# A change to a kernel

A Trainium2 kernel in Tile. Each change is traced through the code before it is run; then its result is given, and at the end why.

## The inputs

From the reference program:

~~~python
kernel_name = 'mk_conv_preact_d2_conv_nhwc128_61e03d'
~~~

The reference program's inputs, by name, type and shape:

~~~text
x: float32 [32, 56, 56, 128]
L0_conv_rpb_table: float32 [169, 4]
L0_conv_w_qkv: float32 [384, 128]
L0_conv_w_proj: float32 [128, 128]
L0_conv_b_proj: float32 [128]
L1_conv_w0: float32 [128, 128, 32]
L1_conv_w1: float32 [128, 128, 32]
L1_conv_W1: float32 [128, 512]
L1_conv_b1: float32 [512]
L1_conv_W2: float32 [512, 128]
L1_conv_b2: float32 [128]
~~~

## The kernel

This version passes the check below. Parts that the changes do not touch are left out, as marked.

~~~python
from contextlib import ExitStack
from itertools import count
import numpy as np
import concourse.bass as bass
import concourse.tile as tile
from concourse import mybir
from concourse._compat import with_exitstack
from concourse.masks import make_identity
F32 = mybir.dt.float32
AF = mybir.ActivationFunctionType
ALU = mybir.AluOpType
AX = mybir.AxisListType
P = 128
S = 56
C = 128
WS = 7
SS = 3
NH = 4
HD = C // NH
WT = WS * WS
NWR = S // WS
RT = WS * S
NT = S * S
NM = 32
FF = 512
NF = FF // P
TC = 2 * S
NCH = NT // TC
NG = NT // (8 * S)
GT = 8 * S
NL = 4 * S
JP = 64
HB = 512
HALVES = (slice(0, P // 2), slice(P // 2, P))
LINE = (slice(0, S), slice(JP, JP + S))
SQRT_S = float(np.sqrt(float(S)))
QS = HD ** (-0.5)
FF_GROUPS = (HB, HB, HB, HB, HB, 320, 256)
FF_AT = (8, 9, 10, 12, 13, 14, 15)
KB = 32
CONV_BEGIN = NWR + 3
TURNED_BY_PE = 2 * NWR
@with_exitstack
def swin_fourier_kernel(
    ctx: ExitStack,
    tc: tile.TileContext,
    x: bass.AP,
# ... lines 48 to 57 left out
    shift_mask: bass.AP,
    group_avg: bass.AP,
    dct: bass.AP,
    idct_w: bass.AP,
    idct_h: bass.AP,
    out: bass.AP,
):
    nc = tc.nc
    NB = x.shape[0]
    const = ctx.enter_context(tc.tile_pool(name="const", bufs=1))
    big = ctx.enter_context(tc.tile_pool(name="big", bufs=1))
    work = ctx.enter_context(tc.tile_pool(name="work", bufs=2))
    small = ctx.enter_context(tc.tile_pool(name="small", bufs=2))
    psum = ctx.enter_context(tc.tile_pool(name="psum", bufs=2, space=bass.MemoryType.PSUM))
    dram = ctx.enter_context(tc.tile_pool(name="dram", bufs=2, space=bass.MemoryType.DRAM))
    def bank(tag, bufs):
        return psum.tile([P, HB], F32, tag=tag, name=tag, bufs=bufs)
    turns = count()
    attn_banks = [bank(f"pa{i}", 1) for i in range(4)]
    for t in attn_banks:
        nc.vector.memset(t, 0.0)
    def attn_bank():
        return attn_banks[next(turns) % 4]
    conv_turns = count()
    conv_banks = [bank(f"pc{i}", 1) for i in range(4)]
    def conv_bank():
        return conv_banks[next(conv_turns) % 4]
    def chunks_of(t, b, n0, n1):
        tok = t[b].rearrange("h w c -> (h w) c")
        wrap = (S - SS) // 2
        def rows(a, e, t0):
            part = tok[t0 : t0 + (e - a) * TC].rearrange("(n r p) c -> r p n c", r=2, p=S)
            for r, ps in enumerate(LINE):
                yield a, e, ps, part[r]
        if n0 < wrap:
            e = min(n1, wrap)
            yield from rows(n0, e, SS * S + n0 * TC)
        if n0 <= wrap < n1:
            yield wrap, wrap + 1, LINE[0], t[b, S - 1].unsqueeze(1)
            yield wrap, wrap + 1, LINE[1], t[b, 0].unsqueeze(1)
        if n1 > wrap + 1:
            a = max(n0, wrap + 1)
            yield from rows(a, n1, (2 * a + SS) % S * S)
    def halved(dst, lhsT, rhs, start=True, stop=True):
        for p in range(0, dst.shape[0], P // 2):
            ps = slice(p, min(p + P // 2, dst.shape[0]))
            nc.tensor.matmul(dst[ps], lhsT=lhsT[:, ps], rhs=rhs, start=start, stop=stop)
    def load_tokens(im, i):
        n0, n1 = WS * i // 2, WS * (i + 1) // 2
        t = xr_sb[i % 2]
        for a, e, p, src in chunks_of(x, im.b, n0, n1):
            nc.sync.dma_start(t[p, a - n0 : e - n0], src)
        im.xr[i] = t
    def add_bias(im, i):
        n = WS * (i + 1) // 2 - WS * i // 2
        piece = im.xr[i][:, :n]
        nc.gpsimd.tensor_tensor(
            piece, piece, bproj.unsqueeze(1).to_broadcast([P, n, C]), ALU.add
        )
    HW = S // 2
    y_of = [big.tile([P, NM * S + JP - S], F32, tag=f"y{k}", name=f"y{k}") for k in range(2)]
    def load_quarter(b, k, u):
        if b > 1:
            t = work.tile([P, HW, KB], F32, tag="xin", name="xin", bufs=1)
        else:
            t = y_of[k][:, : S * KB].rearrange("p (w c) -> p w c", w=S)
            t = t[:, u * HW : (u + 1) * HW]
        rows = slice(k * (S - KB), k * (S - KB) + KB)
        for cb in range(C // KB):
            cs = slice(cb * KB, (cb + 1) * KB)
            queue = nc.scalar if b == 0 and cb % 2 else nc.sync
            queue.dma_start(t[cs], x[b, rows, u * HW : (u + 1) * HW, cs])
        return t
    xins = {}
    for k in range(2):
        for u in range(2):
            xins[0, k, u] = load_quarter(0, k, u)
    x1 = big.tile([P, NCH, C], F32, tag="x1", name="x1")
    xr_sb = [big.tile([P, 4, C], F32, tag=f"xr{i}", name=f"xr{i}") for i in range(2)]
    oT_sb = [big.tile([P, 2 * RT + JP - S], F32, tag=f"oT{i}", name=f"oT{i}") for i in range(2)]
    for t in xr_sb:
        nc.gpsimd.memset(t, 0.0)
    for t in oT_sb:
        nc.gpsimd.memset(t[:, 2 * RT :], 0.0)
    for t in y_of:
        nc.gpsimd.memset(t[:, NM * S :], 0.0)
    valid = const.tile([P, 1], F32, tag="valid", name="valid")
    nc.gpsimd.memset(valid, 0.0)
    for ps in LINE:
        nc.gpsimd.memset(valid[ps], 1.0)
    FIRST = ("wqkv", "bproj")
    def const_load(shape, src, name):
        t = const.tile(shape, F32, tag=name, name=name)
        (nc.scalar if name in FIRST else nc.sync).dma_start(t, src)
        return t
    wqkv = const_load([P, 3 * C], w_qkv_t, "wqkv")
    wproj = const_load([P, C], w_proj_t, "wproj")
    bproj = const_load([P, C], b_proj.partition_broadcast(P), "bproj")
    rpb = work.tile([P, 4, C], F32, tag="zT", name="rpb").rearrange("p n c -> p (n c)")
    rpb = rpb[:, : NH * WT].rearrange("p (h y x) -> p h y x", h=NH, y=WS)
    nc.vector.memset(rpb, 0.0)
    span = 2 * WS - 1
    with nc.allow_non_contiguous_dma(reason="relative position bias, once"):
        cols = work.tile([P, 4, C], F32, tag="zT", name="rpb_cols").rearrange("p n c -> p (n c)")
        cols = cols[:WS, : NH * span * WS].rearrange("p (h y x) -> p h y x", h=NH, y=span)
        for ix in range(WS):
            src = bass.AP(
                rpb_rev.tensor, rpb_rev.offset + WS - 1 - ix, [[span, NH * span], [1, WS]]
            )
            nc.gpsimd.dma_start(
                cols[ix : ix + 1].rearrange("p h y x -> p (h y) x"), src.unsqueeze(0)
            )
        for iy in range(WS):
            nc.gpsimd.dma_start(
                rpb[iy * WS : (iy + 1) * WS], cols[:, :, WS - 1 - iy : span - iy]
            )
    nc.gpsimd.dma_start(rpb[JP : JP + WT], rpb[0:WT])
    mask_sb = work.tile([P, 4, C], F32, tag="res", name="mask").rearrange("p n c -> p (n c)")
    mask_sb = mask_sb[:, : 4 * WT].rearrange("p (r k j) -> p r k j", r=2, k=2)
    nc.vector.memset(mask_sb, 0.0)
    for hh in range(2):
        rows = slice(hh * JP, hh * JP + WT)
        for k, src in enumerate((shift_mask[:, 0, 0:WT], shift_mask[:, 2, JP : JP + WT])):
            nc.gpsimd.dma_start(mask_sb[rows, :, k], src.rearrange("r p j -> p r j"))
    NP = NWR // 2
    bm = const.tile([P, 2, 2, NP, 2, WT], F32, tag="bm", name="bm")
    nc.gpsimd.memset(bm, 0.0)
    rpb_f = rpb.rearrange("p (t u) y x -> p t u (y x)", u=2)
    def bias_and_mask(engine, r, t, half):
        rows = slice(half * JP, half * JP + WT)
        for k, p0, p1 in ((0, 0, NP - half), (1, NP - half, NP)):
            for p in range(p0, p1):
                engine.tensor_tensor(
                    bm[rows, r, t, p],
                    rpb_f[rows, t],
                    mask_sb[rows, r, k].unsqueeze(1).to_broadcast([WT, 2, WT]),
                    ALU.add,
                )
    with nc.allow_non_contiguous_dma(reason="constant, once"):
        every = group_avg.rearrange("p (g c) -> p g c", c=4)[:, :, 0]
        gavg = const_load([P, C // 4], every, "gavg")
    dct_w = const.tile([P, NM, 2], F32, tag="dct_w", name="dct_w")
    dct_h = const.tile([P, NM, 2], F32, tag="dct_h", name="dct_h")
    dct_k = dct.rearrange("p (k q) -> p k q", q=2)
    for ps in LINE:
        r = ps.start
        nc.sync.dma_start(dct_w[ps], dct_k[:S])
        nc.sync.dma_start(dct_h[r : r + S - SS], dct_k[SS:S])
        nc.sync.dma_start(dct_h[r + S - SS : r + S], dct_k[:SS])
    idctw = const.tile([P, 2 * S], F32, tag="idctw", name="idctw")
    idcth = const.tile([P, S, 2], F32, tag="idcth", name="idcth")
    nc.gpsimd.memset(idctw, 0.0)
    nc.gpsimd.memset(idcth, 0.0)
    def back_weights(li):
        with nc.allow_non_contiguous_dma(reason="constant, once"):
            for blk in range(4 * li, 4 * li + 4):
                ls = slice(blk * NM // 2, (blk + 1) * NM // 2)
                modes = slice(blk // 2 * NM + blk % 2, (blk // 2 + 1) * NM, 2)
                nc.sync.dma_start(idctw[ls], idct_w[modes, li * 2 * S : (li + 1) * 2 * S])
                src = idct_h.rearrange("p (h r) -> p h r", r=4)[modes, :, 2 * li : 2 * li + 2]
                nc.sync.dma_start(idcth[ls, : S - SS], src[:, SS:])
                nc.sync.dma_start(idcth[ls, S - SS :], src[:, :SS])
    w1sb = const.tile([P, NM, C], F32, tag="w1sb", name="w1sb")
    w0sb = const.tile([P, NM, C], F32, tag="w0sb", name="w0sb")
    def mix_weights(k):
        dst, src = ((w1sb, w1), (w0sb, w0))[k // 4]
        m = slice(k % 4 * NM // 4, (k % 4 + 1) * NM // 4)
        nc.sync.dma_start(dst[:, m], src[:, m])
    wff1 = const.tile([P, FF], F32, tag="wff1", name="wff1")
    b1sb = const.tile([P, NF], F32, tag="b1sb", name="b1sb")
    wff2 = const.tile([P, NF, C], F32, tag="wff2", name="wff2")
    b2sb = const.tile([P, C], F32, tag="b2sb", name="b2sb")
    b2half = const.tile([P, JP], F32, tag="b2half", name="b2half")
    def ff_weights():
        nc.sync.dma_start(wff1, W1)
        nc.sync.dma_start(b1sb, b1.rearrange("(f p) -> p f", p=P))
        nc.sync.dma_start(wff2, W2.rearrange("(f p) o -> p f o", p=P))
        nc.sync.dma_start(b2sb, b2.partition_broadcast(P))
        for hs in HALVES:
            nc.sync.dma_start(b2half[hs], b2[hs].partition_broadcast(JP))
    mhalf = const.tile([P, 1], F32, tag="mhalf", name="mhalf")
    nc.gpsimd.memset(mhalf, -0.5)
    gmean = const.tile([P, JP], F32, tag="gmean", name="gmean")
    nc.gpsimd.memset(gmean, 0.0)
    for ps in LINE:
        nc.gpsimd.memset(gmean[ps], 1.0 / (4 * NT))
    ident = work.tile([P, HB], F32, tag="hid", name="ident", bufs=NF)[:, :P]
    make_identity(nc, ident)
    k_sb = big.tile([P, 2, NWR, WT], F32, tag="k", name="k")
    heads = const.tile([P, 2], F32, tag="heads", name="heads")
    nc.vector.memset(heads, 0.0)
    for h in range(NH):
        nc.vector.memset(heads[h * HD : (h + 1) * HD, h % 2 : h % 2 + 1], 1.0)
    q_sb = big.tile([P, RT + JP - WT], F32, tag="q", name="q")
    nc.gpsimd.memset(q_sb, 0.0)
    v_sb = [big.tile([P, NP, C], F32, tag=f"v{i}", name=f"v{i}") for i in range(3)]
    AT = NH * NP * WT
    a_ends = [big.tile([P, AT + JP - WT], F32, tag=f"a{i}", name=f"a{i}") for i in range(2)]
    a_sb = [t[:, :AT].rearrange("p (t w j) -> p t w j", t=NH, w=NP) for t in a_ends]
    for t in a_ends:
        nc.gpsimd.memset(t[:, AT:], 0.0)
    def attn_buffer(r):
        return a_sb[r % 3 if r < TURNED_BY_PE + 2 else r % 2]
    blocks = [
        big.tile([P, 2, NH * NP, KB], F32, tag=f"blocks{i}", name=f"blocks{i}") for i in range(2)
    ]
    for t in blocks:
        nc.gpsimd.memset(t, 0.0)
    class Image:
        pass
    def image_begin(b):
        im = Image()
        im.b = b
        im.half, im.xw, im.xr, im.eT = {}, {}, {}, {}
        return im
    ROWS = (KB, KB + SS)
    def turn_quarter(im, k, u):
        slot = WS * ROWS[k]
        if u == 0:
            im.half[k] = big.tile(
                [P, NWR * WS * ROWS[1] + JP - WT], F32, tag="xw", name="xw", bufs=3
            )
            nc.vector.memset(im.half[k][:, NWR * slot : NWR * slot + JP - WT], 0.0)
        slots = im.half[k][:, : NWR * slot].rearrange("p (j h s) -> p s j h", j=NWR, s=WS)
        slots = slots[:, :, :, :KB]
        xin = xins.pop((im.b, k, u)).rearrange("p (m s) c -> p s m c", s=WS)
        m0, m1 = u * NP, (u + 1) * NP
        nc.vector.transpose(slots[:, : WS - SS, m0:m1], xin[:, SS:])
        if u == 0:
            nc.vector.transpose(slots[:, WS - SS :, NWR - 1], xin[:, :SS, 0])
            nc.vector.transpose(slots[:, WS - SS :, : NP - 1], xin[:, :SS, 1:])
        else:
            nc.vector.transpose(slots[:, WS - SS :, m0 - 1 : m1 - 1], xin[:, :SS])
        im.first = (SS * WS, WS * WS)
        windows = im.half[k][:, : NWR * slot].rearrange("p (j t) -> p j t", j=NWR)
        for i in range(NP):
            t0 = im.first[k] + i * WT
            im.xw[NP * k + i] = windows[:, :, t0 : t0 + WT]
    def copy_wrap(im, copy):
        a, b = (
            t[:, : NWR * WS * n].rearrange("p (j h s) -> p j h s", j=NWR, s=WS)
            for t, n in zip((im.half[0], im.half[1]), ROWS)
        )
        copy(b[:, :, KB:], a[:, :, :SS])
    def row_stats(im, i):
        if i == 0:
            im.st = small.tile([P, NWR, 6], F32, tag="st0", name="st0", bufs=2)
        nc.vector.bn_stats(im.st[:, i], im.xw[i])
    stat = const.tile([P, C // 4], F32, tag="stat", name="stat")
    nc.vector.memset(stat, 0.0)
    def image_norm(im):
        GR = C // 16
        def average(out, src):
            sums = small.tile([P, GR], F32, tag="gsums", name="gsums", bufs=2)
            nc.vector.tensor_reduce(
                sums, src.rearrange("p (g c) -> p g c", c=4), axis=AX.X, op=ALU.add
            )
            nc.vector.tensor_scalar(
                out.rearrange("p (g c) -> p g c", c=4),
                sums.unsqueeze(2).to_broadcast([P, GR, 4]),
                0.25,
                None,
                ALU.mult,
            )
        nc.vector.bn_aggr(stat[:, 0:2], im.st)
        turned = small.tile([P, 32], F32, tag="turned", name="turned", bufs=1)
        nc.vector.transpose(turned, stat)
        mean = small.tile([P, 2, 32], F32, tag="gmeans", name="gmeans", bufs=1)
# ... lines 326 to 330 left out
        back = small.tile([P, 2, 32], F32, tag="back", name="back", bufs=2)
# ... lines 332 to 335 left out
        im.mean = small.tile([P, 1], F32, tag="mean0", name="mean0")
        nc.vector.tensor_scalar(im.mean, gm, -1.0, None, ALU.mult)
        ve = small.tile([P, 1], F32, tag="ve", name="ve")
# ... lines 339 to 341 left out
        rstd = small.tile([P, 1], F32, tag="rstd0", name="rstd0")
        nc.gpsimd.tensor_tensor(rstd, ve, mhalf, ALU.pow)
        im.w = work.tile([P, 3 * C], F32, tag="wn", name="wn")
        im.bias = small.tile([P, 5], F32, tag="bqkv", name="bqkv")
        yield
        nb = small.tile([P, 1], F32, tag="nb0", name="nb0")
# ... lines 348 to 351 left out
        yield
        pb = attn_bank()
        halved(pb[:, 0:1], wqkv[:, 2 * C :], nb)
        nc.vector.tensor_copy(im.bias[:, 2:3], pb[:, 0:1])
        yield
    def product_of(im, i, part):
        p = attn_bank()
        w = im.w[:, part * C : (part + 1) * C]
        halved(p[:, :RT].rearrange("p (j t) -> p j t", t=WT), w, im.xw[i])
        if i == 0:
            halved(p[:, RT : RT + 1], w, im.mean)
        return p
    def attn_q(im, i):
        pq = product_of(im, i, 0)
        if i == 0:
            nc.scalar.mul(im.bias[:, 0:1], pq[:, RT : RT + 1], QS)
        nc.scalar.activation(
            q_sb[:, :RT], pq[:, :RT], AF.Identity, bias=im.bias[:, 0:1], scale=QS
        )
    def attn_k(im, i):
        pk = product_of(im, i, 1)
        if i == 0:
            for u in range(2):
                nc.scalar.mul(
                    im.bias[:, 3 + u : 4 + u], pk[:, RT : RT + 1], heads[:, u : u + 1]
                )
        for u in range(2):
            nc.scalar.activation(
                k_sb[:, u],
                pk[:, :RT].rearrange("p (w j) -> p w j", j=WT),
                AF.Identity,
                bias=im.bias[:, 3 + u : 4 + u],
                scale=heads[:, u : u + 1],
            )
    def attn_v(im, i, r):
        pv = attn_bank()
        for w in range(NWR):
            t0 = w * WS * ROWS[i // NP] + im.first[i // NP] + i % NP * WT
            nc.tensor.matmul(
                pv[HALVES[w % 2], w // 2 * C : (w // 2 + 1) * C],
                lhsT=im.half[i // NP][:, t0 : t0 + JP],
                rhs=im.w[:, 2 * C : 3 * C],
                start=True,
                stop=True,
            )
        nc.scalar.copy(v_sb[r % 3].rearrange("j p c -> j (p c)"), pv)
    def attn_scores(im, i, r):
        q, a = q_sb, attn_buffer(r)
        ps = [attn_bank(), attn_bank()]
        for pr in range(NP):
            for hp in range(2):
# ... lines 403 to 419 left out
    def attn_max(r):
        a3 = attn_buffer(r).rearrange("p t w j -> p (t w) j")
        mx = small.tile([P, 2 * NWR], F32, tag="mx", name="mx")
        nc.vector.tensor_reduce(mx, a3, axis=AX.X, op=ALU.max)
        nc.gpsimd.tensor_tensor(
            a3, a3, mx.unsqueeze(2).to_broadcast([P, 2 * NWR, WT]), ALU.subtract
        )
    def attn_exp(r):
        a2 = attn_buffer(r).rearrange("p t w j -> p (t w j)")
        nc.scalar.activation(a2, a2, AF.Exp)
    def attn_recip(r):
        a3 = attn_buffer(r).rearrange("p t w j -> p (t w) j")
        sm = small.tile([P, 2 * NWR], F32, tag="sm", name="sm")
        nc.vector.tensor_reduce(sm, a3, axis=AX.X, op=ALU.add)
        rs = small.tile([P, 2 * NWR], F32, tag="rs", name="rs")
        nc.vector.reciprocal(rs, sm)
        return rs
# ... lines 437 to 448 left out
        for to, src, k, kb in halves:
# ... lines 450 to 456 left out
    def attn_transpose(im, i, r):
        eT = work.tile([P, NH * NP, JP], F32, tag="eT", name="eT")
# ... lines 459 to 477 left out
        im.eT[i] = eT
    def attn_values(im, i, r, both=False):
# ... lines 480 to 483 left out
        HALF = RT // 2
# ... lines 485 to 520 left out
    def attn_project(im, i):
        if i == 0:
            im.scr = dram.tile([S, S, C], F32, tag="scr", name="scr", bufs=2)
        oT = im.oT
        n0, n1 = WS * i // 2, WS * (i + 1) // 2
        base = i // 2 * WS
# ... lines 527 to 545 left out
        for r, ps in enumerate(LINE):
            nc.sync.dma_start(dst[r], piece[ps])
    def attn_sums(im, i):
        n0, n1 = WS * i // 2, WS * (i + 1) // 2
        piece = x1[:, n0:n1]
        if i == 0:
            im.part = small.tile([P, 4, 2, C // 4], F32, tag="part", name="part", bufs=1)
            im.tot = small.tile([P, 2, C // 4], F32, tag="tot", name="tot")
        nc.vector.tensor_reduce(
            im.part[:, i % 4, 0],
            piece.rearrange("p n (g c) -> p g n c", c=4),
            axis=AX.XY,
            op=ALU.add,
        )
    def attn_squares(im, i):
        n0, n1 = WS * i // 2, WS * (i + 1) // 2
        piece = x1[:, n0:n1]
        im.sq = im.xr.pop(i)[:, : n1 - n0]
        if NWR * im.b + i < CONV_BEGIN:
            im.sq = work.tile([P, HB], F32, tag="hid", name="sq", bufs=NF)
            im.sq = im.sq.rearrange("p (n c) -> p n c", c=C)[:, : n1 - n0]
            nc.gpsimd.tensor_tensor(im.sq, piece, piece, ALU.mult)
        else:
            nc.scalar.activation(im.sq, piece, AF.Square, scale=valid)
    def sum_squares(im, i):
        nc.vector.tensor_reduce(
            im.part[:, i % 4, 1],
            im.sq.rearrange("p n (g c) -> p g n c", c=4),
            axis=AX.XY,
            op=ALU.add,
        )
    def add_sums(im, i):
        if i:
            nc.gpsimd.tensor_tensor(
                im.tot, im.part[:, 0] if i == 1 else im.tot, im.part[:, i % 4], ALU.add
            )
    def fourier_stats(im):
# ... lines 583 to 589 left out
        own = small.tile([P, 2, C // 4], F32, tag="own", name="own", bufs=1)
# ... lines 591 to 598 left out
        ms = small.tile([P, 2], F32, tag="ms", name="ms")
        nc.vector.tensor_reduce(ms, own, axis=AX.X, op=ALU.add)
        yield
        nvar = small.tile([P, 1], F32, tag="nm2", name="nm2")
# ... lines 603 to 610 left out
        ve = small.tile([P, 1], F32, tag="ve1", name="ve1")
        nc.gpsimd.tensor_scalar(ve, nvar, -1.0, 1e-5, ALU.mult, ALU.add)
        rstd = small.tile([P, 1], F32, tag="rstd1", name="rstd1")
        nc.gpsimd.tensor_tensor(rstd, ve, mhalf, ALU.pow)
        im.rstd = rstd
        yield
        shift = small.tile([P, 1], F32, tag="shift", name="shift")
# ... lines 618 to 620 left out
        im.shift = shift
        yield
    CH = 7
# ... lines 624 to 629 left out
        py = [conv_bank(), conv_bank()]
# ... lines 631 to 644 left out
        im.py[width, h] = py
    def turn_modes(im, width, h, r):
        p = im.py[width, h][r]
        t = work.tile([P, 4, C], F32, tag="z", name="modes", bufs=4)
        t = t.rearrange("p k c -> p (k c)")[:, : 2 * CH * KB]
        nc.vector.transpose(t, p[:, : 2 * CH * KB])
        im.modes.setdefault((width, h), []).append(t)
    def scale_modes(im, width, h, r):
        y = y_of[width][:, : NM * S].rearrange("p (k h n r) -> p h r n k", k=NM, h=2, r=2)[:, h]
        t = im.modes[width, h][r]
        nc.scalar.mul(y[:, r], t.rearrange("p (n k) -> p n k", k=NM), im.rstd)
    def shift_modes(im, width):
        y = y_of[width][:, :S]
        nc.scalar.activation(y, y, AF.Identity, bias=im.shift)
    def load_columns(im, h):
        t = work.tile([P, 2 * CH, C], F32, tag="htok", name="htok", bufs=1)
        src = im.scr.rearrange("h (n r) c -> r h n c", r=2)
        for r, ps in enumerate(LINE):
            nc.sync.dma_start(t[ps], src[r, :, 2 * CH * h : 2 * CH * (h + 1)])
        im.cols[h] = t
    def mix(im, width, g):
        wmix = w0sb if width else w1sb
        y = y_of[width]
        if g == 0:
            im.zscr[width] = dram.tile([S, 2, NM // 2, C], F32, tag="zscr", name="zscr", bufs=3)
# ... lines 670 to 680 left out
        z = work.tile([P, 4, C], F32, tag="z", name="z", bufs=4)
# ... lines 682 to 686 left out
    LINES = [(l, min(16, S - l)) for l in range(0, S, 16)]
    def load_modes(im, width, g):
        l0, n = LINES[g]
        zT = work.tile([P, 4, C], F32, tag="zT", name="zT", bufs=2)
        nc.sync.dma_start(
            zT[:, : n // 4],
            im.zscr[width][l0 : l0 + n].rearrange("(m r) u k c -> (r u k) m c", r=4),
        )
        im.zT[width, g] = zT
    def modes_back(im, width, g):
        if not width and g == 0:
            im.xf = big.tile([P, S, S], F32, tag="xf", name="xf", bufs=2)
# ... lines 699 to 713 left out
        im.px[width, g] = px
# ... lines 715 to 728 left out
    def ff_in(im, g):
        t0, n = sum(FF_GROUPS[:g]), FF_GROUPS[g]
# ... lines 731 to 733 left out
        res = work.tile([P, 4, C], F32, tag="res", name="res")
# ... lines 735 to 740 left out
        im.res = res
        im.hid = []
        for f in range(NF):
            ph = conv_bank()
            halved(ph[:, :n], wff1[:, f * P : (f + 1) * P], xff[:, t0 : t0 + n])
            hf = work.tile([P, HB], F32, tag="hid", name="hid", bufs=NF)
            nc.scalar.activation(hf[:, :n], ph[:, :n], AF.Relu, bias=b1sb[:, f : f + 1])
            im.hid.append(hf)
    def ff_bias(im, g):
        k, last = FF_GROUPS[g] // P, FF_GROUPS[g] % P
        nc.gpsimd.tensor_tensor(
            im.res[:, :k],
            im.res[:, :k],
            b2sb.unsqueeze(1).to_broadcast([P, k, C]),
            ALU.add,
        )
        if last:
            part = im.res[:, k, :JP]
            nc.gpsimd.tensor_tensor(part, part, b2half, ALU.add)
    def ff_out(im, g):
        t0, n = sum(FF_GROUPS[:g]), FF_GROUPS[g]
# ... lines 762 to 816 left out
    images = {}
    def row(r):
        return (images[r // NWR], r % NWR) if 0 <= r < NB * NWR else (None, 0)
    def fourier(cycle):
        b, c = divmod(cycle - CONV_BEGIN, NWR)
        return [(images[b - k], c + k * NWR) for k in (1, 0) if 0 <= b - k < NB]
    def back_groups(c):
        if c in (5, 6, 7):
            return [(c == 7, (c + 1) % 2 * 2 + j) for j in range(2)]
        return [(True, c // 2 - 3)] if c in (10, 12) else []
    def load_back(cycle):
        for im, c in fourier(cycle):
            for width, g in back_groups(c):
                load_modes(im, width, g)
    def start_stats(im):
        im.stats = fourier_stats(im)
        im.cols, im.zT, im.zscr = {}, {}, {}
        im.py, im.modes, im.px = {}, {}, {}
        next(im.stats)
    def load_first(cycle):
        for im, c in fourier(cycle):
            if c == 0:
                load_columns(im, 0)
    def divide(cycle):
        if row(cycle - 1)[0]:
            attn_divide(cycle - 1, attn_recip(cycle - 1))
    def turn(cycle):
        im, i = row(cycle - 2)
        if im:
            attn_transpose(im, i, cycle - 2)
    def next_tokens(cycle):
        im, i = row(cycle - 2)
        if im:
            load_tokens(im, i)
    def tokens_bias(cycle):
        im, i = row(cycle - 3)
        if im:
            add_bias(im, i)
    def halves_first(cycle):
        begins = [im for im, c in fourier(cycle) if c == 0]
        last, j = row(cycle - 4)
        if cycle % NWR == NWR - 1:
            norm_step(cycle)
        tokens_bias(cycle)
        im, i = row(cycle)
        behind_short = im and i == NWR - 1
        if behind_short:
            attn_q(im, i)
            attn_exp(cycle - 1)
        if cycle == CONV_BEGIN or (cycle - 1) % NWR not in EARLY:
            divide(cycle)
        if last and cycle > CONV_BEGIN:
            attn_sums(last, j)
        next_quarter(cycle)
        if im:
            if not behind_short:
                attn_q(im, i)
            attn_k(im, i)
            if i == NWR - 2:
                wrap_rows(cycle)
        late = im and i in LATE_SQUARES
        if last and cycle > CONV_BEGIN and not late:
            attn_squares(last, j)
            sum_squares(last, j)
        if not late:
            next_tokens(cycle)
        if cycle % NWR == 0:
            norm_step(cycle)
        for im, c in fourier(cycle):
            if c in FF_AT:
                ff_in(im, FF_AT.index(c))
        for im in begins:
            start_stats(im)
    def behind_max(cycle):
        if cycle % NWR == NWR - 1:
            norm_step(cycle)
        turn(cycle)
        for im, c in fourier(cycle):
            if c == 0:
                next(im.stats, None)
            if c in FF_AT:
                ff_bias(im, FF_AT.index(c))
        last, j = row(cycle - 4)
        if last and j < NWR - 1:
            add_sums(last, j)
        next_groups(cycle)
    def has_ff(cycle):
        return any(c in FF_AT for _, c in fourier(cycle))
    def half_columns(cycle, rest=False):
        for im, c in fourier(cycle):
            if rest and c != 3:
                continue
            if c == 3:
                for g in range(2):
                    mix(im, False, g + 2 * rest)
            elif c in (4, 5):
                for g in (2 * c - 8, 2 * c - 7):
                    mix(im, True, g)
    def quarters(cycle):
        def back():
            for im, c in fourier(cycle):
                for width, g in back_groups(c):
                    modes_back(im, width, g)
                    if c < 8:
                        fetch_back(im, width, g)
        if not has_ff(cycle):
            back()
        im, i = row(cycle)
        if im:
            attn_scores(im, i, cycle)
        if has_ff(cycle):
            back()
    def eighths(cycle):
        im, i = row(cycle - 3)
        if im:
            attn_values(im, i, cycle - 3, cycle % NWR in VALUES_BY_ACT)
            if row(cycle)[0] and cycle % NWR in LATE_SQUARES:
                attn_squares(*row(cycle - 4))
        for im, c in fourier(cycle):
            if c == 0:
                for h in range(2):
                    transform(im, True, h)
                    for r in range(2):
                        turn_modes(im, True, h, r)
                next(im.stats)
            if c == 1:
                for r in range(2):
                    scale_modes(im, True, 1, r)
                shift_modes(im, True)
            if c in (1, 2):
                transform(im, False, c - 1)
                if c == 1:
                    load_columns(im, 1)
    def last_fetch(cycle):
        for im, c in fourier(cycle):
            if c > 8:
                for width, g in back_groups(c):
                    fetch_back(im, width, g)
    def columns_turn(cycle, r):
        for im, c in fourier(cycle):
            if c in (1, 2):
                turn_modes(im, False, c - 1, r)
    def scale_first(cycle, r):
        for im, c in fourier(cycle):
            if c == 0 and r == 0:
                for k in range(2):
                    scale_modes(im, True, 0, k)
            elif c in (1, 2):
                scale_modes(im, False, c - 1, r)
                if (c, r) == (2, 1):
                    shift_modes(im, False)
    def norm_step(cycle):
        b = (cycle + 1) // NWR
        if b < NB:
            im = images[b]
            if not hasattr(im, "norm"):
                im.norm = image_norm(im)
            next(im.norm)
# ... lines 975 to 990 left out
    def next_quarter(cycle):
        b, quarter, late, _ = next_steps(cycle)
        if quarter:
            turn_quarter(images[b], *quarter)
        if late and (b, *late) not in xins:
            xins[(b, *late)] = load_quarter(b, *late)
    def wrap_rows(cycle):
        b = next_steps(cycle)[0]
        if b < NB:
            copy_wrap(images[b], nc.scalar.copy)
    def next_groups(cycle):
        b, _, late, rows = next_steps(cycle)
        if late:
            turn_quarter(images[b], *late)
        for j in rows:
            row_stats(images[b], j)
    def last_out(cycle):
        for im, c in fourier(cycle):
            if c in FF_AT:
                ff_out(im, FF_AT.index(c))
    EARLY = (0, 3, 4, 5, 7)
    VALUES_BY_ACT = (3, 6, 7)
    LATE_SQUARES = (6, 7)
    def halves_last(cycle):
        im, i = row(cycle)
        if im:
            attn_v(im, i, cycle)
        scale_first(cycle, 0)
        if has_ff(cycle):
            half_columns(cycle)
        half_columns(cycle, True)
        load_back(cycle + 1)
        next_begin(cycle)
        if cycle % NWR == NWR - 1:
            norm_step(cycle)
        if row(cycle)[0] and cycle % NWR != NWR - 2:
            attn_exp(cycle)
        scale_first(cycle, 1)
        if row(cycle)[0] and cycle % NWR in EARLY:
            divide(cycle + 1)
        im, j = row(cycle - 3)
        if im:
            last_out(cycle)
            attn_project(im, j)
    def next_begin(cycle):
        b, quarter, _, _ = next_steps(cycle + 1)
        if quarter:
            if quarter == (0, 0):
                images[b] = image_begin(b)
            if (b, *quarter) not in xins:
                xins[(b, *quarter)] = load_quarter(b, *quarter)
    def first_rows(cycle):
        im, i = row(cycle)
        im3, i3 = row(cycle - 3)
        if cycle > 3:
            next_tokens(cycle)
        if im:
            attn_q(im, i)
            attn_k(im, i)
        if cycle == NWR:
            norm_step(cycle)
        last, j = row(cycle - 4)
        if last:
            attn_sums(last, j)
        if cycle >= NWR:
            next_quarter(cycle)
        if cycle:
            attn_exp(cycle - 1)
        if im3:
            attn_values(im3, i3, cycle - 3, True)
        tokens_bias(cycle)
        if im:
            attn_scores(im, i, cycle)
            attn_max(cycle)
        if last:
            attn_squares(last, j)
            sum_squares(last, j)
            add_sums(last, j)
        divide(cycle)
        turn(cycle)
        if im3:
            attn_project(im3, i3)
        if cycle in (0, NWR - 1):
            norm_step(cycle)
        if im:
            attn_v(im, i, cycle)
        if cycle == 0:
            for half in range(2):
                bias_and_mask(nc.vector, 1, 1, half)
        next_begin(cycle)
        if cycle < NWR:
            next_quarter(cycle)
        if cycle == NWR - 2:
            wrap_rows(cycle)
        next_groups(cycle)
        if cycle == NWR - 2:
            for _ in range(2):
                norm_step(NWR - 1)
        if cycle in (3, 5):
            back_weights(cycle // 2 - 1)
        if cycle == 6:
            ff_weights()
        if cycle == CONV_BEGIN - 1:
            attn_sums(im3, i3)
            attn_squares(im3, i3)
            sum_squares(im3, i3)
            attn_exp(cycle)
    ET = mybir.EngineType
    with tc.manual_schedule(engines={ET.PE, ET.Activation, ET.DVE, ET.Pool}):
        with tc.manual_schedule(engines={ET.SP}):
            images[0] = image_begin(0)
            for k in range(2):
                for u in range(2):
                    turn_quarter(images[0], k, u)
                if k:
                    copy_wrap(images[0], nc.vector.tensor_copy)
                for u in range(2):
                    xins[1, k, u] = load_quarter(1, k, u)
                for i in range(NP * k, NP * k + NP):
                    row_stats(images[0], i)
            for i in range(2):
                load_tokens(images[0], i)
            for m in range(8):
                mix_weights(m)
            for _ in range(3):
                norm_step(-1)
            for r, t in ((0, 0), (0, 1), (1, 0)):
                for half in range(2):
                    bias_and_mask(nc.vector, r, t, half)
            extra = big.tile([P, S, S], F32, tag="xf", name="a_extra", bufs=2)
            extra = extra.rearrange("p r w -> p (r w)")[:, : AT + JP - WT]
            nc.gpsimd.memset(extra[:, AT:], 0.0)
            a_ends.append(extra)
            a_sb.append(extra[:, :AT].rearrange("p (t w j) -> p t w j", t=NH, w=NP))
            for cycle in range(CONV_BEGIN):
                first_rows(cycle)
        for cycle in range(CONV_BEGIN, NB * NWR + CONV_BEGIN + FF_AT[-1] - NWR + 1):
            halves_first(cycle)
            if not row(cycle - 3)[0]:
                eighths(cycle)
                for r in range(2):
                    columns_turn(cycle, r)
                behind_max(cycle)
                half_columns(cycle)
                half_columns(cycle, True)
                scale_first(cycle, 0)
                scale_first(cycle, 1)
                load_first(cycle)
                last_out(cycle)
                quarters(cycle)
                last_fetch(cycle)
                load_back(cycle + 1)
                continue
            if not has_ff(cycle):
                half_columns(cycle)
            eighths(cycle)
            early = any(c == 10 for _, c in fourier(cycle))
            if early:
                columns_turn(cycle, 0)
            quarters(cycle)
            if row(cycle)[0]:
                attn_max(cycle)
            if not early:
                columns_turn(cycle, 0)
            columns_turn(cycle, 1)
            last_fetch(cycle)
            if row(cycle)[0] and cycle % NWR in LATE_SQUARES:
                sum_squares(*row(cycle - 4))
                next_tokens(cycle)
            behind_max(cycle)
            load_first(cycle)
            halves_last(cycle)
def _constants():
    inner, edge = np.zeros(WS, np.int64), (np.arange(WS) >= WS - SS).astype(np.int64)
    mask = np.zeros((2, 3, P, WT), np.float32)
    for r, rows in enumerate((inner, edge)):
        for s in range(3):
            for half in range(2):
                cols = edge if (s == 2 and half == 1) else inner
                region = (2 * rows[:, None] + cols[None, :]).reshape(-1)
                m = np.where(region[:, None] != region[None, :], -100.0, 0.0)
                mask[r, s, half * JP : half * JP + WT] = m
    gavg = np.kron(np.eye(C // 4), np.full((4, 4), 0.25)).astype(np.float32)
    n = np.arange(S)
    d = np.cos(np.pi * (n[None, :] + 0.5) * np.arange(NM)[:, None] / S) * np.sqrt(2.0 / S)
    d[0] = np.sqrt(1.0 / S)
    two, four = np.eye(2), np.eye(4)
    dct = np.einsum("rq,kw->rwkq", two, d).reshape(TC, 2 * NM)
    idct_w = np.einsum("rq,kw->rkqw", four, d).reshape(4 * NM, NL)
    idct_h = np.einsum("rq,kh->rkhq", four, d).reshape(4 * NM, NL)
    out = {"shift_mask": mask, "group_avg": gavg, "dct": dct}
    out |= {"idct_w": idct_w, "idct_h": idct_h}
    return {k: np.ascontiguousarray(v, dtype=np.float32) for k, v in out.items()}
def kernel(**inputs):
    import concourse.bacc as _bacc
# ... lines 1186 to 1203 left out
    for name, a in given.items():
        a = np.ascontiguousarray(a)
        arrays[f"in_{name}_dram"] = a
        args.append(
            nc.dram_tensor(
                f"in_{name}_dram", a.shape, mybir.dt.from_np(a.dtype), kind="ExternalInput"
            ).ap()
        )
    args.append(nc.dram_tensor("out_0_dram", x.shape, F32, kind="ExternalOutput").ap())
    with tile.TileContext(nc) as tc:
        swin_fourier_kernel(tc, *args)
    r = _run(nc, [arrays], core_ids=[0])
    return r.results[0]["out_0_dram"]
~~~

## The check

Each version is built for the chip and then run in the instruction-level simulator with its race detector on. The run must end, and the outputs must be finite and agree with the reference within bounds. A version can fail by a data race, a semaphore race, a deadlock, NaN or inf, wrong values, a read of memory that it has not written, or a refusal by the build. The simulator fills memory that was never written with NaN and refuses most reads of bytes that still belong to an earlier tile. Tile gives a tile its slot at its first write; tiles of one tag take their slots in the order in which the code first writes them, while other ready work may be reordered; a deadlock over slots is found when the kernel is built.

## Change 1, to the kernel above

~~~diff
--- before.py
+++ after.py
@@ -72,6 +72,10 @@
     dram = ctx.enter_context(tc.tile_pool(name="dram", bufs=2, space=bass.MemoryType.DRAM))
     def bank(tag, bufs):
         return psum.tile([P, HB], F32, tag=tag, name=tag, bufs=bufs)
+    ET = mybir.EngineType
+    ctx.enter_context(tc.manual_schedule(engines={ET.PE, ET.Activation, ET.DVE, ET.Pool}))
+    in_order = ctx.enter_context(ExitStack())
+    in_order.enter_context(tc.manual_schedule(engines={ET.SP}))
     turns = count()
     attn_banks = [bank(f"pa{i}", 1) for i in range(4)]
     for t in attn_banks:
@@ -125,13 +129,37 @@
         rows = slice(k * (S - KB), k * (S - KB) + KB)
         for cb in range(C // KB):
             cs = slice(cb * KB, (cb + 1) * KB)
-            queue = nc.scalar if b == 0 and cb % 2 else nc.sync
-            queue.dma_start(t[cs], x[b, rows, u * HW : (u + 1) * HW, cs])
+            nc.sync.dma_start(t[cs], x[b, rows, u * HW : (u + 1) * HW, cs])
         return t
+    turned_in = work.tile([P, 4, C], F32, tag="z", name="turned_in", bufs=4)
+    turned_in = turned_in.rearrange("p n c -> p (n c)")[:, :S]
+    nc.gpsimd.memset(turned_in, 0.0)
+    for part, base in (
+        (turned_in[:, : S - SS], -SS),
+        (turned_in[:, : S - SS], -SS - JP),
+        (turned_in[:, S - SS :], 0),
+        (turned_in[:, S - SS :], -JP),
+    ):
+        nc.gpsimd.affine_select(
+            out=part,
+            in_=part,
+            compare_op=ALU.not_equal,
+            fill=1.0,
+            base=base,
+            pattern=[[-1, part.shape[1]]],
+            channel_multiplier=1,
+        )
+    NQ = NCH // 4
+    def lines_of(p):
+        t = y_of[p // 2][:, : 2 * NQ * C].rearrange("p (n c) -> p n c", c=C)
+        return t[:, p % 2 * NQ : (p % 2 + 1) * NQ]
+    def load_lines(p):
+        for a, e, ps, src in chunks_of(x, 0, NQ * p, NQ * (p + 1)):
+            queue = nc.sync if ps == LINE[0] else nc.scalar
+            queue.dma_start(lines_of(p)[ps, a - NQ * p : e - NQ * p], src)
     xins = {}
-    for k in range(2):
-        for u in range(2):
-            xins[0, k, u] = load_quarter(0, k, u)
+    for p in range(4):
+        load_lines(p)
     x1 = big.tile([P, NCH, C], F32, tag="x1", name="x1")
     xr_sb = [big.tile([P, 4, C], F32, tag=f"xr{i}", name=f"xr{i}") for i in range(2)]
     oT_sb = [big.tile([P, 2 * RT + JP - S], F32, tag=f"oT{i}", name=f"oT{i}") for i in range(2)]
@@ -167,11 +195,13 @@
             nc.gpsimd.dma_start(
                 cols[ix : ix + 1].rearrange("p h y x -> p (h y) x"), src.unsqueeze(0)
             )
-        for iy in range(WS):
-            nc.gpsimd.dma_start(
-                rpb[iy * WS : (iy + 1) * WS], cols[:, :, WS - 1 - iy : span - iy]
-            )
-    nc.gpsimd.dma_start(rpb[JP : JP + WT], rpb[0:WT])
+    def place_rpb():
+        with nc.allow_non_contiguous_dma(reason="relative position bias, once"):
+            for iy in range(WS):
+                nc.sync.dma_start(
+                    rpb[iy * WS : (iy + 1) * WS], cols[:, :, WS - 1 - iy : span - iy]
+                )
+            nc.sync.dma_start(rpb[JP : JP + WT], rpb[0:WT])
     mask_sb = work.tile([P, 4, C], F32, tag="res", name="mask").rearrange("p n c -> p (n c)")
     mask_sb = mask_sb[:, : 4 * WT].rearrange("p (r k j) -> p r k j", r=2, k=2)
     nc.vector.memset(mask_sb, 0.0)
@@ -193,17 +223,19 @@
                     mask_sb[rows, r, k].unsqueeze(1).to_broadcast([WT, 2, WT]),
                     ALU.add,
                 )
-    with nc.allow_non_contiguous_dma(reason="constant, once"):
-        every = group_avg.rearrange("p (g c) -> p g c", c=4)[:, :, 0]
-        gavg = const_load([P, C // 4], every, "gavg")
+    gavg = const.tile([P, C // 4], F32, tag="gavg", name="gavg")
     dct_w = const.tile([P, NM, 2], F32, tag="dct_w", name="dct_w")
     dct_h = const.tile([P, NM, 2], F32, tag="dct_h", name="dct_h")
-    dct_k = dct.rearrange("p (k q) -> p k q", q=2)
-    for ps in LINE:
-        r = ps.start
-        nc.sync.dma_start(dct_w[ps], dct_k[:S])
-        nc.sync.dma_start(dct_h[r : r + S - SS], dct_k[SS:S])
-        nc.sync.dma_start(dct_h[r + S - SS : r + S], dct_k[:SS])
+    def dct_weights():
+        dct_k = dct.rearrange("p (k q) -> p k q", q=2)
+        for ps in LINE:
+            r = ps.start
+            nc.sync.dma_start(dct_w[ps], dct_k[:S])
+            nc.sync.dma_start(dct_h[r : r + S - SS], dct_k[SS:S])
+            nc.sync.dma_start(dct_h[r + S - SS : r + S], dct_k[:SS])
+        with nc.allow_non_contiguous_dma(reason="constant, once"):
+            every = group_avg.rearrange("p (g c) -> p g c", c=4)[:, :, 0]
+            nc.sync.dma_start(gavg, every)
     idctw = const.tile([P, 2 * S], F32, tag="idctw", name="idctw")
     idcth = const.tile([P, S, 2], F32, tag="idcth", name="idcth")
     nc.gpsimd.memset(idctw, 0.0)
@@ -261,8 +293,9 @@
     blocks = [
         big.tile([P, 2, NH * NP, KB], F32, tag=f"blocks{i}", name=f"blocks{i}") for i in range(2)
     ]
-    for t in blocks:
-        nc.gpsimd.memset(t, 0.0)
+    def clear_blocks():
+        for t in blocks:
+            nc.gpsimd.memset(t, 0.0)
     class Image:
         pass
     def image_begin(b):
@@ -271,13 +304,43 @@
         im.half, im.xw, im.xr, im.eT = {}, {}, {}, {}
         return im
     ROWS = (KB, KB + SS)
+    def half_begin(im, k):
+        slot = WS * ROWS[k]
+        im.half[k] = big.tile(
+            [P, NWR * WS * ROWS[1] + JP - WT], F32, tag="xw", name="xw", bufs=3
+        )
+        nc.vector.memset(im.half[k][:, NWR * slot : NWR * slot + JP - WT], 0.0)
+    def half_windows(im, k):
+        im.first = (SS * WS, WS * WS)
+        windows = im.half[k][:, : NWR * WS * ROWS[k]].rearrange("p (j t) -> p j t", j=NWR)
+        for i in range(NP):
+            t0 = im.first[k] + i * WT
+            im.xw[NP * k + i] = windows[:, :, t0 : t0 + WT]
+    def turn_lines(im, p):
+        k = p // 2
+        slots = im.half[k][:, : NWR * WS * ROWS[k]]
+        slots = slots.rearrange("p (j h s) -> p h j s", j=NWR, s=WS)
+        banks = [(conv_bank, attn_bank)[k]() for _ in range(2)]
+        for n in range(NQ):
+            for r, ps in enumerate(LINE):
+                nc.tensor.matmul(
+                    banks[r][:, n * S : (n + 1) * S],
+                    lhsT=lines_of(p)[ps, n],
+                    rhs=turned_in[ps],
+                    start=True,
+                    stop=True,
+                )
+        for r, t in enumerate(banks):
+            h = 2 * NQ * p + r + (SS if k == 0 else WS - S // 2)
+            nc.scalar.copy(
+                slots[:, h : h + 2 * NQ - 1 : 2],
+                t[:, :RT].rearrange("p (n j s) -> p n j s", n=NQ, s=WS),
+            )
+            nc.vector.bn_stats(im.st[:, 2 * p + r], t[:, :RT])
     def turn_quarter(im, k, u):
         slot = WS * ROWS[k]
         if u == 0:
-            im.half[k] = big.tile(
-                [P, NWR * WS * ROWS[1] + JP - WT], F32, tag="xw", name="xw", bufs=3
-            )
-            nc.vector.memset(im.half[k][:, NWR * slot : NWR * slot + JP - WT], 0.0)
+            half_begin(im, k)
         slots = im.half[k][:, : NWR * slot].rearrange("p (j h s) -> p s j h", j=NWR, s=WS)
         slots = slots[:, :, :, :KB]
         xin = xins.pop((im.b, k, u)).rearrange("p (m s) c -> p s m c", s=WS)
@@ -288,11 +351,7 @@
             nc.vector.transpose(slots[:, WS - SS :, : NP - 1], xin[:, :SS, 1:])
         else:
             nc.vector.transpose(slots[:, WS - SS :, m0 - 1 : m1 - 1], xin[:, :SS])
-        im.first = (SS * WS, WS * WS)
-        windows = im.half[k][:, : NWR * slot].rearrange("p (j t) -> p j t", j=NWR)
-        for i in range(NP):
-            t0 = im.first[k] + i * WT
-            im.xw[NP * k + i] = windows[:, :, t0 : t0 + WT]
+        half_windows(im, k)
     def copy_wrap(im, copy):
         a, b = (
             t[:, : NWR * WS * n].rearrange("p (j h s) -> p j h s", j=NWR, s=WS)
@@ -1095,71 +1154,75 @@
             attn_squares(im3, i3)
             sum_squares(im3, i3)
             attn_exp(cycle)
-    ET = mybir.EngineType
-    with tc.manual_schedule(engines={ET.PE, ET.Activation, ET.DVE, ET.Pool}):
-        with tc.manual_schedule(engines={ET.SP}):
-            images[0] = image_begin(0)
-            for k in range(2):
-                for u in range(2):
-                    turn_quarter(images[0], k, u)
-                if k:
-                    copy_wrap(images[0], nc.vector.tensor_copy)
-                for u in range(2):
-                    xins[1, k, u] = load_quarter(1, k, u)
-                for i in range(NP * k, NP * k + NP):
-                    row_stats(images[0], i)
-            for i in range(2):
-                load_tokens(images[0], i)
-            for m in range(8):
-                mix_weights(m)
-            for _ in range(3):
-                norm_step(-1)
-            for r, t in ((0, 0), (0, 1), (1, 0)):
-                for half in range(2):
-                    bias_and_mask(nc.vector, r, t, half)
-            extra = big.tile([P, S, S], F32, tag="xf", name="a_extra", bufs=2)
-            extra = extra.rearrange("p r w -> p (r w)")[:, : AT + JP - WT]
-            nc.gpsimd.memset(extra[:, AT:], 0.0)
-            a_ends.append(extra)
-            a_sb.append(extra[:, :AT].rearrange("p (t w j) -> p t w j", t=NH, w=NP))
-            for cycle in range(CONV_BEGIN):
-                first_rows(cycle)
-        for cycle in range(CONV_BEGIN, NB * NWR + CONV_BEGIN + FF_AT[-1] - NWR + 1):
-            halves_first(cycle)
-            if not row(cycle - 3)[0]:
-                eighths(cycle)
-                for r in range(2):
-                    columns_turn(cycle, r)
-                behind_max(cycle)
-                half_columns(cycle)
-                half_columns(cycle, True)
-                scale_first(cycle, 0)
-                scale_first(cycle, 1)
-                load_first(cycle)
-                last_out(cycle)
-                quarters(cycle)
-                last_fetch(cycle)
-                load_back(cycle + 1)
-                continue
-            if not has_ff(cycle):
-                half_columns(cycle)
+    images[0] = image_begin(0)
+    images[0].st = small.tile([P, NWR, 6], F32, tag="st0", name="st0", bufs=2)
+    for k in range(2):
+        half_begin(images[0], k)
+        edge = images[0].half[k][:, : NWR * WS * ROWS[k]]
+        edge = edge.rearrange("p (j t) -> p j t", j=NWR)[:, :, : SS * WS]
+        nc.vector.memset(edge, 0.0)
+        for p in (2 * k, 2 * k + 1):
+            turn_lines(images[0], p)
+        half_windows(images[0], k)
+    place_rpb()
+    for k in range(2):
+        for u in range(2):
+            xins[1, k, u] = load_quarter(1, k, u)
+    for i in range(2):
+        load_tokens(images[0], i)
+    for m in range(8):
+        mix_weights(m)
+    dct_weights()
+    for _ in range(3):
+        norm_step(-1)
+    clear_blocks()
+    for r, t in ((0, 0), (0, 1), (1, 0)):
+        for half in range(2):
+            bias_and_mask(nc.vector, r, t, half)
+    extra = big.tile([P, S, S], F32, tag="xf", name="a_extra", bufs=2)
+    extra = extra.rearrange("p r w -> p (r w)")[:, : AT + JP - WT]
+    nc.gpsimd.memset(extra[:, AT:], 0.0)
+    a_ends.append(extra)
+    a_sb.append(extra[:, :AT].rearrange("p (t w j) -> p t w j", t=NH, w=NP))
+    for cycle in range(CONV_BEGIN):
+        first_rows(cycle)
+    in_order.close()
+    for cycle in range(CONV_BEGIN, NB * NWR + CONV_BEGIN + FF_AT[-1] - NWR + 1):
+        halves_first(cycle)
+        if not row(cycle - 3)[0]:
             eighths(cycle)
-            early = any(c == 10 for _, c in fourier(cycle))
-            if early:
-                columns_turn(cycle, 0)
+            for r in range(2):
+                columns_turn(cycle, r)
+            behind_max(cycle)
+            half_columns(cycle)
+            half_columns(cycle, True)
+            scale_first(cycle, 0)
+            scale_first(cycle, 1)
+            load_first(cycle)
+            last_out(cycle)
             quarters(cycle)
-            if row(cycle)[0]:
-                attn_max(cycle)
-            if not early:
-                columns_turn(cycle, 0)
-            columns_turn(cycle, 1)
             last_fetch(cycle)
-            if row(cycle)[0] and cycle % NWR in LATE_SQUARES:
-                sum_squares(*row(cycle - 4))
-                next_tokens(cycle)
-            behind_max(cycle)
-            load_first(cycle)
-            halves_last(cycle)
+            load_back(cycle + 1)
+            continue
+        if not has_ff(cycle):
+            half_columns(cycle)
+        eighths(cycle)
+        early = any(c == 10 for _, c in fourier(cycle))
+        if early:
+            columns_turn(cycle, 0)
+        quarters(cycle)
+        if row(cycle)[0]:
+            attn_max(cycle)
+        if not early:
+            columns_turn(cycle, 0)
+        columns_turn(cycle, 1)
+        last_fetch(cycle)
+        if row(cycle)[0] and cycle % NWR in LATE_SQUARES:
+            sum_squares(*row(cycle - 4))
+            next_tokens(cycle)
+        behind_max(cycle)
+        load_first(cycle)
+        halves_last(cycle)
 def _constants():
     inner, edge = np.zeros(WS, np.int64), (np.arange(WS) >= WS - SS).astype(np.int64)
     mask = np.zeros((2, 3, P, WT), np.float32)
~~~

### Trace

1. The diff, in order.
 - (a) `manual_schedule` for PE, Activation, DVE and Pool is entered before the first bank memset. SP joins through `in_order`.
 - (b) `load_quarter` uses only `nc.sync`. `turned_in` (tag `z`, 4 bufs, [128, 56]) gets a memset and four `affine_select`s.
 - (c) `lines_of` and `load_lines` fill `y_of` in place of image 0's quarters.
 - (d) The rpb placement moves into `place_rpb` on SP. gavg and dct move into `dct_weights`. The clear of `blocks` moves into `clear_blocks`.
 - (e) `half_begin` and `half_windows` are split out of `turn_quarter`. `turn_lines` is new: PE matmuls into banks pc*/pa*, a ScalarE copy into `xw`, and `bn_stats` from PSUM.
 - (f) The driver for image 0 uses `turn_lines` plus an `edge` memset. `copy_wrap` and `row_stats` are dropped for image 0. The rest is dedented, with `in_order.close()` before the main loop.

2. (a) Could the wider manual order make a cycle? Take Pool first. It issues the memset of `turned_in`, the selects, the other memsets, the `cols` DMAs, and the mask DMAs, which need the DVE memset of `mask_sb`. DVE before that point has only the attn-bank memsets and the `rpb` and mask memsets. Activation first issues DMAs from `x`, `wqkv` and `bproj`. SP reaches `place_rpb` after `wproj`, and that needs the Pool `cols` DMAs and the DVE rpb memset. None of these wait on anything later in the text, so no cycle is seen.

3. (b) Is `turned_in` the right permutation? The first select has base -3 and value p-3-j, so a one lands at j=p-3 for p=3..55, columns 0..52. The third gives column 53+p for p=0..2. The others repeat this from partition 64: p=67..119 and 64..66. At p=56 the first select would need j=53, outside its 53 columns. Output column w' therefore takes w=w'+3 mod 56. The old transposes did the same: s<4 took `xin` column 7m+s+3, and the last three took the next window's first three. Every byte is covered by the memset, and Pool stays on SBUF.

4. (c) Space and source: NCH=28 and NQ=7, so 2*7*128=1792 floats fit a `y_of` tile of 1792+8. The lines loaded for p=0 are chunks 0..6. For p=3, `rows(21,26)` fills positions 0..4, the wrap pair (original rows 55 and 0) fills position 5, and chunk 27 (t0=(54+3)%56*56=56, rows 1 and 2) fills position 6. All seven positions are written on both LINE ranges. Partitions 56..63 and 120..127 are not written, and `lines_of(p)[ps, n]` does not read them.

5. (e) The PE writes. Each matmul has K=56, M=128, N=56. r=0 starts at partition 0 and r=1 at 64, two different row tiles. The Trainium skill, in its PSUM page, says that two row tiles must not write one bank at once. Do they? `banks[0]` takes only r=0 and `banks[1]` only r=1: p=0 uses pc0/pc1, p=1 pc2/pc3, p=2 pa0/pa1, p=3 pa2/pa3. Each bank receives 7*56=392 fp32, within 512. `start=True` on every matmul clears bits and not data, and nothing accumulates. Both counters advance by four, so the later rotation is unchanged.

6. The readers are ScalarE `copy` and DVE `bn_stats`, on the same bank. Could they collide? They read one tile, so the tracked same-bank accesses of two engines are serialised. `bn_stats` covers 392 values into `im.st[:, 2p+r]`, indices 0..7, which is all NWR=8 entries with equal counts. The union is the 56 rows, so the aggregate is the same.

7. Placement in `xw`, half 1: slot size 7*35=245. h=14p+r+7-28, so p=2 starts at 7 and p=3 at 21, with last row 34. Windows start at offset 49 (row 7). `attn_v` reads `t0 : t0 + JP`, 64 columns against a window of 49. For i%4=3, t0=49+147=196 within the slot, so it reads 196..259: rows 28..34 (196..244), then 0..14 of the next slot. `edge` clears 0..20 of every slot, and `half_begin` clears 1960..1974 past the last one. Everything read there is written.

8. Half 0: slot size 7*32=224. h=14p+r+3. p=0 gives rows 3..16; p=1 gives r=0: 17,19,..,29 and r=1: 18,20,..,30. `edge` gives rows 0..2. Is row 31 (offsets 217..223) written by anything? The old `turn_quarter` wrote all 32 rows (`[:, :, :, :KB]`). The new path writes rows 0..30 only, and the `half_begin` memset covers 1792..1806, past all slots.

9. Is row 31 read? `attn_q` and `attn_k` use `im.xw[3]`, 168..216, which is written. `attn_v` at i=3 has t0=w*224+21+147, so for w=0 it reads 168..231. That includes 217..223, which has no writer, and then 224..231, the next slot's edge. w=3 reads 889..895 and w=7 reads 1785..1791, both without a writer. The tile is the first of tag `xw` in pool `big`, so no earlier tile filled it.

10. Consequence: those columns of `lhsT` are the output partitions 49..55 of each half. The memory fill is NaN, so at cycle 3 the matmul leaves NaN in partitions 49..55 (and 113..119) of `pv`. `nc.scalar.copy` moves the whole bank into `v_sb[0]`. How `attn_values` contracts these rows is left out. NaN is already on the way in PSUM and `v_sb`, and a zero weight would not remove it.

11. Remaining places. `load_quarter(1, ...)` overwrites `y_of` after the matmuls that read it, as a tracked write after read. `dct_weights` comes before the first `fourier_stats`, so gavg has its writer. `clear_blocks` comes before cycle 0's `turn`. `place_rpb` comes before `bias_and_mask`. Image 0 has no entries in `xins` and none is popped in the printed driver; `next_steps` is left out.

12. Weighing: no refusal, cycle or race appears on the printed lines. The fault in steps 8 to 10 occurs on every schedule, first in `attn_v` for row 3 of image 0. It is a read of never-written bytes that shows itself as NaN. Since such memory is filled with NaN and no earlier tile owns it, NaN is the likelier report, and the unwritten-read class is the close alternative. The forecast is a failure with NaN.

Verdict before the run: it produces NaN or inf (chance of passing: 12 in 100).

### Result

The version read memory that it had not written, or went out of bounds.

~~~text
RuntimeError: Attempt to read data for sbuf tensor xw_201 (id: 49) accessed memory that's partially uninitialized
~~~

## Trying a fix

Step 9 found this: the message's `xw_201` is likely the `half[0]` tile, read by `attn_v` over offsets 217..223 of each slot. The repair must write slot row 31 beside the `edge` memset. Half 1 needs nothing: its rows 3..6 are unread.

~~~diff
--- before.py
+++ after.py
@@ -1162,4 +1162,8 @@
         edge = edge.rearrange("p (j t) -> p j t", j=NWR)[:, :, : SS * WS]
         nc.vector.memset(edge, 0.0)
+        if k == 0:
+            last_row = images[0].half[k][:, : NWR * WS * ROWS[k]]
+            last_row = last_row.rearrange("p (j t) -> p j t", j=NWR)[:, :, (KB - 1) * WS :]
+            nc.vector.memset(last_row, 0.0)
         for p in (2 * k, 2 * k + 1):
             turn_lines(images[0], p)
~~~

The added memset covers offsets 217..223 in all eight slots of half 0, so every 64-column read in `attn_v` finds written bytes. It is disjoint from rows 3..30 that `turn_lines` fills, and it takes no space. The zeros reach only the padding rows 49..55 of each half, where other finite values stood before. A value error or race hidden by the early stop, or in left-out lines, is the remaining risk; a pass is the likelier outcome. Chance of passing: 87 in 100.

The patched version passed the check.

The pass confirms that the unwritten last row of half 0 was the only fault the check could reach; the patched version was not run on a chip. The patch cures the fault by supplying the missing bytes. It keeps all of the change and gives up only one more small DVE memset at the start. The added lines write only the tile of half 0, so the pass also bears out that `xw_201` is that tile.

## Why change 1 failed

The rule comes from the check: a version can fail by a read of bytes never written, and here the matmul's read in `attn_v` is refused. In the earlier kernel `turn_quarter` wrote all 32 rows of each slot through `slots[:, :, :, :KB]`, so the surplus columns that `attn_v` reads were always written. In the changed kernel `edge` and `turn_lines` write rows 0..30 of each slot of half 0, and nothing writes row 31, whose bytes `attn_v` reads at row 3 of image 0.

On a chip they would hold leftover bytes and reach partitions 49..55 and 113..119 of `v_sb`. Whether `attn_values` lets them count is left out, so harm there is unclear; not run.

The trace in hindsight. The forecast missed the kind of failure, but steps 8 and 9 reached the true cause. Step 10 is false: "the matmul leaves NaN in partitions 49..55"; the run stopped with the refused read, before any NaN value was reported. Step 12 is false: "NaN is the likelier report"; the message is "partially uninitialized". The result settles the doubt between those two classes. The closures on the permutation, PSUM banks, chunk positions and half 1 lie in lines the patched version keeps, and its pass agrees with them. Step 10 left `attn_values` open, and step 11 left `next_steps` open; neither decides the case.

To carry over. When a new producer replaces one that filled a padded layout, list the rows it writes per slot and compare them with the widest slice any consumer reads, here 64 columns for a 49-token window. Where the checker tracks unwritten bytes, expect it to stop at that read, before NaN appears.
